# Expert block: deeper software pipeline that runs across token-group boundaries, with the last group peeled out of the tensor, scalar and vector loops

A Trainium2 kernel in raw Bass, reviewed for correctness before it was run.

## The reference

~~~python
import numpy as np
import jax
import jax.numpy as jnp
def _softmax(x, axis=-1):
    return jax.nn.softmax(x, axis=axis)
def _gelu(x):
    return jax.nn.gelu(x, approximate=True)
def _silu(x):
    return jax.nn.silu(x)
def _sigmoid(x):
    return jax.nn.sigmoid(x)
def _layernorm(x, axis=-1, eps=1e-05):
    m = jnp.mean(x, axis=axis, keepdims=True)
    v = jnp.var(x, axis=axis, keepdims=True)
    return (x - m) / jnp.sqrt(v + eps)
def _scatter_add(tgt, idx, src, axis=0):
    return tgt.at[idx].add(src)
def _segment_sum(src, seg, n):
    return jax.ops.segment_sum(src, seg, n)
kernel_name = 'mk_hybrid_d1_jaxref_r8_d2dd53'
def setup_inputs(seed: int=0):
    np.random.seed(seed)
    _w = jnp.asarray
    def _L0_attn_a_setup():
        import jax, jax.numpy as jnp
        import numpy as np
        B_, L, D_MODEL = (2, 512, 256)
        H, P, N, G, K = (32, 64, 128, 1, 4)
        EPS = 1e-05
        INTER = H * P
        CONV_DIM = INTER + 2 * G * N
        PROJ = INTER + CONV_DIM + H
        def _silu(x):
            return x * jax.nn.sigmoid(x)
        def _mamba2_mixer(hidden_states, W_in, conv_w, conv_b, dt_bias, A_log, D_param, norm_w, W_out):
            b, l, _ = hidden_states.shape
            proj = jnp.einsum('bld,pd->blp', hidden_states, W_in)
            gate = proj[..., :INTER]
            hBC = proj[..., INTER:INTER + CONV_DIM]
            dt = proj[..., INTER + CONV_DIM:]
            xc = jnp.transpose(hBC, (0, 2, 1))
            conv = jax.lax.conv_general_dilated(xc, conv_w[:, None, :], window_strides=(1,), padding=[(K - 1, 0)], dimension_numbers=('NCH', 'OIH', 'NCH'), feature_group_count=CONV_DIM)
            hBC = _silu(jnp.transpose(conv + conv_b[None, :, None], (0, 2, 1)))
            xs = hBC[..., :INTER].reshape(b, l, H, P)
            Bm = hBC[..., INTER:INTER + G * N].reshape(b, l, G, N)
            Cm = hBC[..., INTER + G * N:].reshape(b, l, G, N)
            Bh = jnp.repeat(Bm, H // G, axis=2)
            Ch = jnp.repeat(Cm, H // G, axis=2)
            dt = jax.nn.softplus(dt + dt_bias)
            A = -jnp.exp(A_log)
            dA = jnp.exp(dt * A)
            def step(h, inp):
                dA_t, dt_t, x_t, B_t, C_t = inp
                u = (dt_t[:, :, None] * x_t)[..., None] * B_t[:, :, None, :]
                h = dA_t[:, :, None, None] * h + u
                y = jnp.einsum('bhpn,bhn->bhp', h, C_t)
                return (h, y)
            tm = lambda a: jnp.moveaxis(a, 1, 0)
            h0 = jnp.zeros((b, H, P, N), hidden_states.dtype)
            _, ys = jax.lax.scan(step, h0, (tm(dA), tm(dt), tm(xs), tm(Bh), tm(Ch)))
            y = jnp.moveaxis(ys, 0, 1) + D_param[None, None, :, None] * xs
            y = y.reshape(b, l, INTER)
            g = y * _silu(gate)
            g = g * jax.lax.rsqrt(jnp.mean(g * g, axis=-1, keepdims=True) + EPS) * norm_w
            return jnp.einsum('bli,di->bld', g, W_out)
        key = jax.random.key(seed)
        ks = jax.random.split(key, 5)
        hidden_states = jax.random.normal(ks[0], (B_, L, D_MODEL), jnp.float32)
        W_in = jax.random.normal(ks[1], (PROJ, D_MODEL), jnp.float32) * 0.02
        conv_w = jax.random.normal(ks[2], (CONV_DIM, K), jnp.float32) * 0.1
        conv_b = jnp.zeros((CONV_DIM,), jnp.float32)
        dt_bias = jnp.ones((H,), jnp.float32)
        A_log = jnp.log(jnp.arange(1, H + 1, dtype=jnp.float32))
        D_param = jnp.ones((H,), jnp.float32)
        norm_w = jnp.ones((INTER,), jnp.float32)
        W_out = jax.random.normal(ks[3], (D_MODEL, INTER), jnp.float32) * 0.02
        return dict(hidden_states=hidden_states, W_in=W_in, conv_w=conv_w, conv_b=conv_b, dt_bias=dt_bias, A_log=A_log, D_param=D_param, norm_w=norm_w, W_out=W_out)
    _L0_attn_a_in = _L0_attn_a_setup()
    def _L0_attn_b_setup():
        import jax, jax.numpy as jnp
        import numpy as np
        B, S, D = (2, 256, 256)
        H = 16
        HD = D // H
        key = jax.random.key(seed)
        k1, k2, k3 = jax.random.split(key, 3)
        x = jax.random.normal(k1, (B, S, D), dtype=jnp.float32)
        w_qkv = jax.random.normal(k2, (D, 3 * D), dtype=jnp.float32) * (1.0 / np.sqrt(D))
        b_qkv = jnp.zeros((3 * D,), dtype=jnp.float32)
        w_out = jax.random.normal(k3, (D, D), dtype=jnp.float32) * (1.0 / np.sqrt(D))
        b_out = jnp.zeros((D,), dtype=jnp.float32)
        return {'x': x, 'w_qkv': w_qkv, 'b_qkv': b_qkv, 'w_out': w_out, 'b_out': b_out}
    _L0_attn_b_in = _L0_attn_b_setup()
    def _L0_ffn_setup():
        import jax, jax.numpy as jnp
        import numpy as np
        HIDDEN = 256
        INTER = 96
        N_EXPERTS = 32
        TOP_K = 8
        key = jax.random.key(seed)
        k = jax.random.split(key, 5)
        s = 1.0 / np.sqrt(HIDDEN)
        return {'hidden_states': jax.random.normal(k[0], (1, 128, HIDDEN), jnp.float32), 'gate_w': jax.random.normal(k[1], (HIDDEN, N_EXPERTS), jnp.float32) * s, 'w_gate': jax.random.normal(k[2], (N_EXPERTS, HIDDEN, INTER), jnp.float32) * s, 'w_up': jax.random.normal(k[3], (N_EXPERTS, HIDDEN, INTER), jnp.float32) * s, 'w_down': jax.random.normal(k[4], (N_EXPERTS, INTER, HIDDEN), jnp.float32) * (1.0 / np.sqrt(INTER))}
    _L0_ffn_in = _L0_ffn_setup()
    _d = {'L0_attn_a_hidden_states': _L0_attn_a_in['hidden_states'], 'L0_attn_a_W_in': _L0_attn_a_in['W_in'], 'L0_attn_a_conv_w': _L0_attn_a_in['conv_w'], 'L0_attn_a_conv_b': _L0_attn_a_in['conv_b'], 'L0_attn_a_dt_bias': _L0_attn_a_in['dt_bias'], 'L0_attn_a_A_log': _L0_attn_a_in['A_log'], 'L0_attn_a_D_param': _L0_attn_a_in['D_param'], 'L0_attn_a_norm_w': _L0_attn_a_in['norm_w'], 'L0_attn_a_W_out': _L0_attn_a_in['W_out'], 'L0_attn_b_w_qkv': _L0_attn_b_in['w_qkv'], 'L0_attn_b_b_qkv': _L0_attn_b_in['b_qkv'], 'L0_attn_b_w_out': _L0_attn_b_in['w_out'], 'L0_attn_b_b_out': _L0_attn_b_in['b_out'], 'L0_ffn_gate_w': _L0_ffn_in['gate_w'], 'L0_ffn_w_gate': _L0_ffn_in['w_gate'], 'L0_ffn_w_up': _L0_ffn_in['w_up'], 'L0_ffn_w_down': _L0_ffn_in['w_down']}
    _x0 = _d['L0_attn_a_hidden_states']
    _d['L0_attn_a_hidden_states'] = jax.random.normal(jax.random.fold_in(jax.random.key(seed), 1), (8, 256, 256), dtype=_x0.dtype)
    del _x0
    return _d
def reference(L0_attn_a_hidden_states, L0_attn_a_W_in, L0_attn_a_conv_w, L0_attn_a_conv_b, L0_attn_a_dt_bias, L0_attn_a_A_log, L0_attn_a_D_param, L0_attn_a_norm_w, L0_attn_a_W_out, L0_attn_b_w_qkv, L0_attn_b_b_qkv, L0_attn_b_w_out, L0_attn_b_b_out, L0_ffn_gate_w, L0_ffn_w_gate, L0_ffn_w_up, L0_ffn_w_down):
    def _L0_attn_a_ref(hidden_states, W_in, conv_w, conv_b, dt_bias, A_log, D_param, norm_w, W_out):
        import jax, jax.numpy as jnp
        import numpy as np
        B_, L, D_MODEL = (2, 512, 256)
        H, P, N, G, K = (32, 64, 128, 1, 4)
        EPS = 1e-05
        INTER = H * P
        CONV_DIM = INTER + 2 * G * N
        PROJ = INTER + CONV_DIM + H
        def _silu(x):
            return x * jax.nn.sigmoid(x)
        def _mamba2_mixer(hidden_states, W_in, conv_w, conv_b, dt_bias, A_log, D_param, norm_w, W_out):
            b, l, _ = hidden_states.shape
            proj = jnp.einsum('bld,pd->blp', hidden_states, W_in)
            gate = proj[..., :INTER]
            hBC = proj[..., INTER:INTER + CONV_DIM]
            dt = proj[..., INTER + CONV_DIM:]
            xc = jnp.transpose(hBC, (0, 2, 1))
            conv = jax.lax.conv_general_dilated(xc, conv_w[:, None, :], window_strides=(1,), padding=[(K - 1, 0)], dimension_numbers=('NCH', 'OIH', 'NCH'), feature_group_count=CONV_DIM)
            hBC = _silu(jnp.transpose(conv + conv_b[None, :, None], (0, 2, 1)))
            xs = hBC[..., :INTER].reshape(b, l, H, P)
            Bm = hBC[..., INTER:INTER + G * N].reshape(b, l, G, N)
            Cm = hBC[..., INTER + G * N:].reshape(b, l, G, N)
            Bh = jnp.repeat(Bm, H // G, axis=2)
            Ch = jnp.repeat(Cm, H // G, axis=2)
            dt = jax.nn.softplus(dt + dt_bias)
            A = -jnp.exp(A_log)
            dA = jnp.exp(dt * A)
            def step(h, inp):
                dA_t, dt_t, x_t, B_t, C_t = inp
                u = (dt_t[:, :, None] * x_t)[..., None] * B_t[:, :, None, :]
                h = dA_t[:, :, None, None] * h + u
                y = jnp.einsum('bhpn,bhn->bhp', h, C_t)
                return (h, y)
            tm = lambda a: jnp.moveaxis(a, 1, 0)
            h0 = jnp.zeros((b, H, P, N), hidden_states.dtype)
            _, ys = jax.lax.scan(step, h0, (tm(dA), tm(dt), tm(xs), tm(Bh), tm(Ch)))
            y = jnp.moveaxis(ys, 0, 1) + D_param[None, None, :, None] * xs
            y = y.reshape(b, l, INTER)
            g = y * _silu(gate)
            g = g * jax.lax.rsqrt(jnp.mean(g * g, axis=-1, keepdims=True) + EPS) * norm_w
            return jnp.einsum('bli,di->bld', g, W_out)
        return _mamba2_mixer(hidden_states, W_in, conv_w, conv_b, dt_bias, A_log, D_param, norm_w, W_out)
    def _L0_attn_b_ref(x, w_qkv, b_qkv, w_out, b_out):
        import jax, jax.numpy as jnp
        import numpy as np
        B, S, D = (2, 256, 256)
        H = 16
        HD = D // H
        batch, seq_len, channels = x.shape
        qkv = x @ w_qkv + b_qkv
        q, k, v = jnp.split(qkv, 3, axis=-1)
        def heads(t):
            return t.reshape(batch, seq_len, H, HD).transpose(0, 2, 1, 3)
        q, k, v = (heads(q), heads(k), heads(v))
        scale = 1.0 / np.sqrt(HD).astype(np.float32)
        attn = jnp.einsum('bhqd,bhkd->bhqk', q, k) * scale
        causal = jnp.tril(jnp.ones((seq_len, seq_len), dtype=bool))
        attn = jnp.where(causal, attn, -jnp.inf)
        attn = jax.nn.softmax(attn, axis=-1)
        y = jnp.einsum('bhqk,bhkd->bhqd', attn, v)
        y = y.transpose(0, 2, 1, 3).reshape(batch, seq_len, channels)
        return y @ w_out + b_out
    def _L0_ffn_ref(hidden_states, gate_w, w_gate, w_up, w_down):
        import jax, jax.numpy as jnp
        import numpy as np
        HIDDEN = 256
        INTER = 96
        N_EXPERTS = 32
        TOP_K = 8
        B, S, H = hidden_states.shape
        E = gate_w.shape[1]
        x = hidden_states.reshape(-1, H)
        T = x.shape[0]
        K = TOP_K
        P = T * K
        C = 2 * (P // E)
        probs = jax.nn.softmax(x @ gate_w, axis=-1)
        w, sel = jax.lax.top_k(probs, K)
        w = w / jnp.sum(w, axis=-1, keepdims=True)
        flat_e = sel.reshape(-1)
        flat_t = jnp.repeat(jnp.arange(T), K)
        flat_w = w.reshape(-1)
        order = jnp.argsort(flat_e)
        se = flat_e[order]
        start = jnp.searchsorted(se, jnp.arange(E))
        pos = jnp.arange(P) - start[se]
        slot = jnp.where(pos < C, se * C + pos, E * C)
        slot_pair = jnp.full((E * C,), P, dtype=jnp.int32).at[slot].set(order.astype(jnp.int32), mode='drop')
        t_slot = jnp.concatenate([flat_t, jnp.array([T])])[slot_pair]
        w_slot = jnp.concatenate([flat_w, jnp.zeros((1,), flat_w.dtype)])[slot_pair]
        x_pad = jnp.concatenate([x, jnp.zeros((1, H), x.dtype)], axis=0)
        xg = x_pad[t_slot].reshape(E, C, H)
        g = jnp.einsum('ech,ehi->eci', xg, w_gate)
        u = jnp.einsum('ech,ehi->eci', xg, w_up)
        y = jnp.einsum('eci,eih->ech', jax.nn.silu(g) * u, w_down).reshape(E * C, H)
        out = jnp.zeros((T + 1, H), x.dtype).at[t_slot].add(w_slot[:, None] * y)
        return out[:T].reshape(B, S, H)
    x = L0_attn_a_hidden_states
    x = x + _L0_attn_a_ref(_layernorm(x, axis=-1), L0_attn_a_W_in, L0_attn_a_conv_w, L0_attn_a_conv_b, L0_attn_a_dt_bias, L0_attn_a_A_log, L0_attn_a_D_param, L0_attn_a_norm_w, L0_attn_a_W_out)
    x = x + _L0_ffn_ref(_layernorm(x, axis=-1), L0_ffn_gate_w, L0_ffn_w_gate, L0_ffn_w_up, L0_ffn_w_down)
    x = x + _L0_attn_b_ref(_layernorm(x, axis=-1), L0_attn_b_w_qkv, L0_attn_b_b_qkv, L0_attn_b_w_out, L0_attn_b_b_out)
    x = x + _L0_ffn_ref(_layernorm(x, axis=-1), L0_ffn_gate_w, L0_ffn_w_gate, L0_ffn_w_up, L0_ffn_w_down)
    return x
_drawn_inputs = setup_inputs
def setup_inputs(seed=0):
    import zlib
    import numpy as np
    out = dict(_drawn_inputs(seed))
    spreads = {'L0_attn_a_conv_b': (0.0, 0.1),
     'L0_attn_a_dt_bias': (1.0, 0.2),
     'L0_attn_a_D_param': (1.0, 0.2),
     'L0_attn_a_norm_w': (1.0, 0.2),
     'L0_attn_b_b_qkv': (0.0, 0.1),
     'L0_attn_b_b_out': (0.0, 0.1)}
    factors = {}
    for name, (base, spread) in spreads.items():
        noise = np.random.default_rng([zlib.crc32(name.encode()), seed]).standard_normal(out[name].shape)
        drawn = base * np.exp(spread * noise) if base else spread * noise
        out[name] = jnp.asarray(drawn.astype(out[name].dtype))
    for name, factor in factors.items():
        out[name] = (out[name] * factor).astype(out[name].dtype)
    return out
~~~

## The kernel before

This version passed the check below.

Parts that the change does not touch are left out, as marked.

~~~python
from contextlib import ExitStack
import concourse.bass as bass
from concourse import mybir
ALU = mybir.AluOpType
ACT = mybir.ActivationFunctionType
AXX = mybir.AxisListType.X
F32 = mybir.dt.float32
BF16 = mybir.dt.bfloat16
F16 = mybir.dt.float16
I32 = mybir.dt.int32
ds = bass.ds
P = 128
B, L, D = 8, 256, 256
T = B * L
NT = T // P
KD = D // P
TB = L // P
NORM_EPS = 1e-5
H, PH, N, TAPS = 32, 64, 128, 4
INTER = H * PH
CONV = INTER + 2 * N
PROJ = INTER + CONV + H
CT = CONV // P
XT = INTER // P
HG = 8
NHG = H // HG
AH, HD = 16, 16
SCALE = HD ** -0.5
NEG = -1.0e30
E, FI, TOPK = 32, 96, 8
CAP = 2 * (T * TOPK // E)
FT = E * FI // P
GT_TOK = 512
NG = T // GT_TOK
PARTS = 3
X_SCALE = 1024.0
TOP = 2.0 ** 14
PASSES = ((0, 0), (0, 1), (1, 0))
EXPONENT = 0x7F800000
class Core:
    def __init__(self, nc, stack):
        self.nc, self.stack, self.sems = nc, stack, []
    def sb(self, name, shape, dt=F32):
        return self.stack.enter_context(self.nc.sbuf_tensor(name, shape, dt))
    def sem(self, name):
        self.sems.append(self.stack.enter_context(self.nc.semaphore(name)))
# ... lines 47 to 53 left out
def normalise(nc, tag, c, load=None):
    with ExitStack() as inner:
# ... lines 56 to 71 left out
        with nc.Block() as block:
            @block.vector
            def _(dve):
# ... lines 75 to 79 left out
                dve.wait_ge(v, NT)
                dve.tensor_tensor(mean[:, :], st[:, :, 1], st[:, :, 4], ALU.add).then_inc(v, 1)
                dve.tensor_tensor(half[:, :], st[:, :, 1], st[:, :, 4], ALU.subtract).then_inc(v, 1)
                dve.tensor_tensor(var[:, :], st[:, :, 2], st[:, :, 5], ALU.add).then_inc(v, 1)
                dve.wait_ge(v, NT + 3)
                dve.tensor_scalar(mean[:, :], mean[:, :], 0.5, None, ALU.mult).then_inc(v, 1)
                dve.scalar_tensor_tensor(half[:, :], half[:, :], 0.25, half[:, :], ALU.mult, ALU.mult).then_inc(v, 1)
                dve.tensor_scalar(var[:, :], var[:, :], 1.0 / D, NORM_EPS, ALU.mult, ALU.add).then_inc(v, 1)
                dve.wait_ge(v, NT + 6)
                dve.tensor_tensor(var[:, :], var[:, :], half[:, :], ALU.add).then_inc(v, 1)
                dve.wait_ge(v, NT + 7)
                dve.tensor_scalar(var[:, :], var[:, :], X_SCALE ** -2, None, ALU.mult).then_inc(v, 1)
                dve.wait_ge(rstd_ready, 1)
                with dve.Fori(0, NT // 2) as i:
# ... lines 94 to 98 left out
                    for j in range(2):
                        dve.wait_ge(high, 2 * i + j + 1)
                        tok = ds((2 * i + j) * P, P)
                        dve.tensor_tensor(c.xT[:, 1, :, tok], banks[j][:, 0:D].rearrange("p (k t) -> p k t", k=KD),
                                          c.xT[:, 0, :, tok], ALU.subtract).then_inc(copied, 1)
            @block.gpsimd
            def _(pool):
# ... lines 106 to 120 left out
            def _(act):
                with act.Fori(0, NT // 2) as i:
                    for j in range(2):
                        act.wait_ge(turned, 2 * i + j + 3)
                        act.activation(c.xT[:, 0, :, ds((2 * i + j) * P, P)],
                                       banks[j][:, 0:D].rearrange("p (k t) -> p k t", k=KD), ACT.Copy).then_inc(high, 1)
        ph.retire()
def split_weights(nc, tag, c, jobs):
    nj = len(jobs)
    scale, unscale = c.sb(tag + "_scale", [P, nj]), c.sb(tag + "_unscale", [P, nj])
    with ExitStack() as inner:
# ... lines 132 to 137 left out
        CH = 1536
        pieces = [(i, a, min(a + CH, parts.shape[2])) for i, (_, _, parts) in enumerate(jobs)
                  for a in range(0, parts.shape[2], CH)]
        with nc.Block() as block:
# ... lines 142 to 150 left out
            def _(dve):
                for i in range(nj):
                    dve.wait_ge(loaded[i], 16)
                    dve.reduce_max(mx[:, i:i + 1], raw[i][:, :], axis=AXX, apply_absolute_value=True).then_inc(max_ready, 1)
                dve.wait_ge(most_ready, 1)
                dve.tensor_scalar(most[:, :], most[:, :], 1e-30, None, ALU.max).then_inc(floor_ready, 1)
# ... lines 157 to 161 left out
                dve.wait_ge(inverse_ready, 1)
                dve.reciprocal(scale[:, :], unscale[:, :]).then_inc(scale_ready, 1)
                for n, (i, a, b) in enumerate(pieces):
                    dve.wait_ge(high_ready, n + 1)
# ... lines 166 to 168 left out
            def _(act):
                act.wait_ge(scale_ready, 1)
                for i, a, b in pieces:
                    act.activation(jobs[i][2][:, 0, a:b], raw[i][:, a:b], ACT.Copy, scale=scale[:, i:i + 1]).then_inc(high_ready, 1)
        p.retire()
    return scale, unscale
def split_matmul(pe, out, w, x, start=True):
    for n, (i, j) in enumerate(PASSES):
        for k in range(KD):
# ... lines 178 to 180 left out
def mixer(nc, c, w):
    with ExitStack() as outer:
# ... lines 183 to 194 left out
        cum_parts = nc.dram_tensor("cum_parts", [PARTS, H, T], BF16, kind="Internal").ap()
        ncum_parts = nc.dram_tensor("neg_cum_parts", [PARTS, H, T], BF16, kind="Internal").ap()
        with ExitStack() as inner:
# ... lines 198 to 212 left out
            with nc.Block() as block:
# ... lines 214 to 232 left out
                def _(pe):
                    for q in range(T // 512):
                        split_matmul(pe, banks[q][0:H, :], lambda i, k: w_in[:, i, k, PROJ - H:PROJ],
                                     lambda i, k: c.xT[:, i, k, q * 512:(q + 1) * 512]).then_inc(dt_proj, 1)
                    pe.wait_ge(dt_ready, 1)
                    for t in range(NT):
# ... lines 239 to 241 left out
                def _(act):
# ... lines 243 to 248 left out
                    act.wait_ge(dt_turned, 1)
                    act.activation(dt_tok[:, :, :], banks[7][:, :].rearrange("p (t h) -> p t h", h=H), ACT.Copy).then_inc(dt_copied, 1)
                    for i in range(PARTS):
                        act.wait_ge(part_ready, i + 1)
                        act.activation(npart[i][:, :], part[i][:, :], ACT.Copy, scale=-1.0).then_inc(npart_ready, 1)
                @block.vector
                def _(dve):
# ... lines 256 to 260 left out
                    for q in range(T // 512):
                        dve.wait_ge(dt_proj, q + 1)
                        dve.tensor_scalar(z[:, q * 512:(q + 1) * 512], banks[q][0:H, :], undo[0:H, 0:1], dtb[:, 0:1],
                                          ALU.mult, ALU.add).then_inc(z_ready, 1)
                    dve.wait_ge(z_ready, 4)
                    dve.scalar_tensor_tensor(e[:, :], z[:, :], -1.0, z[:, :], ALU.mult, ALU.min).then_inc(nabs_ready, 1)
                    dve.wait_ge(exp_ready, 1)
                    dve.tensor_scalar(u[:, :], e[:, :], 1.0, None, ALU.add).then_inc(u_ready, 1)
                    dve.wait_ge(ln_ready, 1)
                    dve.tensor_scalar(a[:, :], u[:, :], -1.0, None, ALU.add).then_inc(less_ready, 1)
                    dve.wait_ge(less_ready, 1)
                    dve.scalar_tensor_tensor(r[:, :], a[:, :], 0.0, a[:, :], ALU.is_equal, ALU.add).then_inc(safe_ready, 1)
                    dve.scalar_tensor_tensor(dt[:, :], a[:, :], 0.0, e[:, :], ALU.is_equal, ALU.mult).then_inc(tiny_ready, 1)
                    dve.wait_ge(safe_ready, 1)
# ... lines 275 to 280 left out
                    dve.wait_ge(tiny_ready, 1)
                    dve.tensor_tensor(lg[:, :], lg[:, :], dt[:, :], ALU.add).then_inc(sum_ready, 1)
                    dve.wait_ge(sum_ready, 1)
                    dve.scalar_tensor_tensor(dt[:, :], z[:, :], 0.0, lg[:, :], ALU.max, ALU.add).then_inc(dt_ready, 1)
                    dve.wait_ge(dt_ready, 1)
                    dve.wait_ge(a_ready, 2)
# ... lines 287 to 291 left out
                    for b in range(B):
                        dve.tensor_tensor_scan(z[:, b * L:(b + 1) * L], ones[:, :], a[:, b * L:(b + 1) * L], 0.0,
                                               ALU.mult, ALU.add).then_inc(cum_ready, 1)
                    dve.wait_ge(cum_ready, B)
                    for i in range(PARTS):
# ... lines 297 to 306 left out
def mixer_loop(nc, c, w_in, w_out, nrm_w, conv_w, conv_b, d_row, dt_tok, loaded_in, loaded_out, cum_parts, ncum_parts, undo, p):
    OFF_X, OFF_B = INTER, 2 * INTER
    PAIRS = [(XT, XT + 1)] + [(2 * i, 2 * i + 1) for i in range(XT // 2)]
    NP = len(PAIRS)
    GU = TB * INTER // 512
    XU = TB * XT // 4
    EU = 3 * H // 4
    TR = EU // 3
    ES = 6
# ... lines 316 to 346 left out
    GR, GD, XT_D, TD, XD, ER, XP, YD, YA, OR, XA, SQ = 1, 1, 1, 2, 2, 12, 2, 2, 1, 2, 1, 2
    with nc.Block() as block:
        @block.sync
        def _(sp):
            with sp.Fori(0, B) as b:
                for g in range(NHG):
                    sp.wait_ge(consts, 3)
                    sp.wait_ge(e_ready, EU * b + 6 * g - 6 + ER)
                    sp.dma_start(rrow[0:2 * PARTS:2, g % 2, :, :],
                                 cum_parts[:, g * HG:(g + 1) * HG, ds(b * L, L)]).then_inc(rows[g % 2], 16)
                    sp.dma_start(lrow[1:2 * PARTS:2, g % 2, :, :],
                                 ncum_parts[:, g * HG:(g + 1) * HG, ds(b * L, L)]).then_inc(rows[g % 2], 16)
        @block.tensor
        def _(pe):
# ... lines 361 to 365 left out
            with pe.Fori(0, B) as b:
                for u, pr in enumerate(PAIRS):
# ... lines 368 to 375 left out
                    mm.then_inc(pair_ready, 1)
                pe.wait_ge(silu_done, NP * b + 1)
                pe.wait_ge(turn_done, XU * b + TD)
                pe.matmul(bank[6][:, 0:L], cv[:, XT, 0:P], cv[:, XT + 1, :], start=True, stop=True)
                pe.matmul(bank[6][:, L:L + P], cv[:, XT, P:L], cv[:, XT + 1, P:L], start=True, stop=True).then_inc(g_ready, 1)
                for g in range(GU):
                    t, n = divmod(g, GU // TB)
# ... lines 383 to 387 left out
                    split_matmul(pe, bank[u % 2][:, :], lambda i, k: c.xT[:, i, k, ds(b * L + t * P, P)],
                                 lambda i, k: w_in[:, i, k, n * 512:(n + 1) * 512]).then_inc(gate_ready, 1)
                for v in range(XU):
                    t, q = divmod(v, XU // TB)
                    u = NP + GU + v
                    pe.wait_ge(silu_done, NP * b + 2 * q + 3)
                    if v < 2:
                        pe.wait_ge(gate_done, GU * b + GU - 1 + v + GD)
# ... lines 396 to 422 left out
                def outputs(tr):
# ... lines 424 to 426 left out
                    if tr == 0:
                        pe.wait_ge(x_added, TB * b + XA)
                    if tr == 0:
                        pe.wait_ge(xdt_done, XU * (b + 1) + XD)
# ... lines 431 to 465 left out
        def _(act):
# ... lines 467 to 472 left out
            with act.Fori(0, B) as b:
                for u, pr in enumerate(PAIRS + [None]):
# ... lines 475 to 480 left out
                    if u >= 1:
                        q = PAIRS[u - 1]
                        act.wait_ge(conv_done, NP * b + u)
                        act.activation(cv[:, q[0]:q[1] + 1, :], cv[:, q[0]:q[1] + 1, :], ACT.Silu).then_inc(silu_done, 1)
                for g in range(GU):
                    t, n = divmod(g, GU // TB)
                    act.wait_ge(gate_ready, GU * b + g + 1 + GR)
                    act.activation(gate[:, t, n * 512:(n + 1) * 512], bank[(NP + g) % 2][:, :], ACT.Silu,
                                   scale=undo[:, 0:1]).then_inc(gate_done, 1)
                for v in range(XU):
                    act.wait_ge(xturn_ready, XU * b + v + 1)
                    act.wait_ge(xdt_done, XU * b + v - 1 + XD)
                    act.activation(stage[:, v % 2, :], bank[(NP + GU + v) % 2][:, :], ACT.Copy).then_inc(xturn_done, 1)
                def squares(g):
                    for t in range(TB):
# ... lines 496 to 507 left out
                for v in range(XU):
# ... lines 509 to 512 left out
                    act.activation(gT[:, t, 4 * q:4 * q + 4, :], bank[6 + v % 2][:, :].rearrange("p (a t) -> p a t", a=4),
                                   ACT.Copy).then_inc(turn_done, 1)
        @block.gpsimd
        def _(pool):
# ... lines 517 to 525 left out
            with pool.Fori(0, B) as b:
# ... lines 527 to 539 left out
                for g in range(NHG):
                    pool.wait_ge(y_added, NHG * b + g + 1 + YA)
                    pool.wait_ge(gate_done, GU * (b + 1) + GD)
                    for t in range(TB):
                        part = slice(g * 512, (g + 1) * 512)
                        pool.tensor_tensor(yg[:, t, part], yg[:, t, part], gate[:, t, part], ALU.mult).then_inc(gated, 1)
                pool.wait_ge(ms_ready, b + 1)
                pool.tensor_tensor(rs[:, :], ms[:, :], expo[:, :], ALU.pow).then_inc(rs_ready, 1)
        @block.vector
        def _(dve):
            dve.sem_inc(y_added, YA)
            dve.sem_inc(x_added, XA)
            with dve.Fori(0, B) as b:
                for u, pr in enumerate(PAIRS):
                    dve.wait_ge(tap_done, NP * b + u + 1)
                    for k in range(TAPS - 1):
# ... lines 556 to 558 left out
                        for j, ch in enumerate(pr):
                            ins = dve.scalar_tensor_tensor(
                                cv[:, ch, back:L], bank[u % 2][:, j * L:(j + 1) * L - back],
                                conv_w[:, ch, TAPS - 1 - back:TAPS - back], cv[:, ch, back:L], ALU.mult, ALU.add)
                        ins.then_inc(tap_dve if k < TAPS - 2 else conv_done, 1)
                dve.wait_ge(g_ready, b + 1)
                dve.tensor_copy(gsb[:, :], bank[6][:, 0:3 * P]).then_inc(g_done, 1)
# ... lines 566 to 589 left out
                dve.wait_ge(ss_ready, b + 1)
                dve.tensor_scalar(ms[:, :], ms[:, :], 1.0 / INTER, NORM_EPS, ALU.mult, ALU.add).then_inc(ms_ready, 1)
                dve.wait_ge(rs_ready, b + 1)
                for t in range(TB):
                    dve.wait_ge(out_ready, TB * b + t + 1 + OR)
                    xt = c.x[:, ds(TB * b + t, 1), :].rearrange("p a d -> p (a d)")
                    ins = dve.scalar_tensor_tensor(xt, bank[4 + t][:, 0:D], rs[:, t:t + 1], xt, ALU.mult, ALU.add)
                    ins.then_inc(x_added, 1)
    p.retire()
def route(nc, c, tag, wT, w_router, undo_router, hidden_scale):
    with ExitStack() as inner:
        p = Core(nc, inner)
        sb, sem = (lambda n, *r: p.sb(f"{tag}_{n}", *r)), (lambda n: p.sem(f"{tag}_r_{n}"))
        bank = c.bank
        lgT = sb("lgT", [E, T])
# ... lines 605 to 609 left out
        (lg_ready, lgT_ready, turned, max_ready, sub_ready, exp_ready, sum_ready, inv_ready, prob_ready, best_ready,
         rest_ready, pick_ready, pickb_ready, wsum_ready, winv_ready, w_ready, pos_ready, kept_ready, part_ready,
         left_ready, wide_ready, w_turned, done) = (sem(n) for n in (
             "lg", "lgT", "turned", "max", "sub", "exp", "sum", "inv", "prob", "best", "rest", "pick", "pickb",
             "wsum", "winv", "w", "pos", "kept", "part", "left", "wide", "w_turned", "done"))
        wide = lambda t2: t2[:, :].unsqueeze(2).broadcast_to([P, NT, E])
        with nc.Block() as block:
            @block.tensor
            def _(pe):
                for q in range(T // 512):
                    split_matmul(pe, bank[q][0:E, :], lambda i, k: w_router[:, i, k, :],
                                 lambda i, k: c.xT[:, i, k, q * 512:(q + 1) * 512]).then_inc(lg_ready, 1)
                for t in range(NT):
                    if t % 4 == 0:
# ... lines 624 to 626 left out
                pe.wait_ge(pickb_ready, 1)
                pe.matmul(bank[5][:, :], c.earlier[:, :], pickb[:, :, :], start=True, stop=True)
                for t in range(NT - 1):
                    mm = pe.matmul(bank[5][:, (t + 1) * E:], c.onesb[:, :],
                                   pickb[:, t:t + 1, :].broadcast_to([P, NT - 1 - t, E]),
                                   start=False, stop=True, skip_group_check=True)
                mm.then_inc(pos_ready, 1)
                pe.wait_ge(wide_ready, 1)
                for t in range(NT):
                    mm = pe.transpose(bank[t // 4][0:PARTS * E, (t % 4) * P:(t % 4 + 1) * P],
# ... lines 637 to 640 left out
            def _(act):
                for q in range(T // 512):
                    act.wait_ge(lg_ready, q + 1)
                    act.activation(lgT[:, q * 512:(q + 1) * 512], bank[q][0:E, :], ACT.Copy,
                                   scale=undo_router[0:E, 0:1]).then_inc(lgT_ready, 1)
                act.wait_ge(sub_ready, 1)
                act.activation(lg[:, :, :], lg[:, :, :], ACT.Exp).then_inc(exp_ready, 1)
                act.wait_ge(part_ready, PARTS)
                act.activation(partsf[:, :, :, :], parts[:, :, :, :], ACT.Copy).then_inc(wide_ready, 1)
                for q in range(4):
                    act.wait_ge(w_turned, q + 1)
                    act.activation(wT[:, q * 512:(q + 1) * 512], bank[q][0:PARTS * E, :], ACT.Copy).then_inc(done, 1)
            @block.vector
            def _(dve):
                logits = bank[4][:, :].rearrange("p (t e) -> p t e", e=E)
                dve.wait_ge(turned, 1)
                dve.reduce_max(top[:, :], logits, axis=AXX).then_inc(max_ready, 1)
                dve.wait_ge(max_ready, 1)
                dve.tensor_tensor(lg[:, :, :], logits, wide(top), ALU.subtract).then_inc(sub_ready, 1)
                dve.wait_ge(exp_ready, 1)
                dve.reduce_sum(tot[:, :], lg[:, :, :], axis=AXX).then_inc(sum_ready, 1)
                dve.wait_ge(sum_ready, 1)
                dve.reciprocal(inv[:, :], tot[:, :]).then_inc(inv_ready, 1)
                dve.wait_ge(inv_ready, 1)
                dve.tensor_tensor(lg[:, :, :], lg[:, :, :], wide(inv), ALU.mult).then_inc(prob_ready, 1)
                dve.wait_ge(prob_ready, 1)
                for t in range(NT):
                    dve.max(best[:, t, :], lg[:, t, :]).then_inc(best_ready, 1)
                for t in range(NT):
                    dve.wait_ge(best_ready, t + 1)
                    dve.match_replace(out=rest[:, t, :], in_to_replace=best[:, t, :], in_values=lg[:, t, :], imm_value=-1.0).then_inc(rest_ready, 1)
                dve.wait_ge(rest_ready, NT)
                dve.tensor_scalar(pickb[:, :, :], rest[:, :, :], 0.0, None, ALU.is_lt).then_inc(pickb_ready, 1)
                dve.tensor_scalar(pick[:, :, :], rest[:, :, :], 0.0, None, ALU.is_lt).then_inc(pick_ready, 1)
                dve.reduce_sum(tot[:, :], best[:, :, :], axis=AXX).then_inc(wsum_ready, 1)
                dve.wait_ge(wsum_ready, 1)
                dve.reciprocal(inv[:, :], tot[:, :]).then_inc(winv_ready, 1)
                dve.wait_ge(winv_ready, 1)
                dve.wait_ge(pick_ready, 1)
                dve.tensor_tensor(lg[:, :, :], lg[:, :, :], wide(inv), ALU.mult).then_inc(w_ready, 1)
                dve.wait_ge(w_ready, 1)
                dve.scalar_tensor_tensor(lg[:, :, :], lg[:, :, :], hidden_scale, pick[:, :, :], ALU.mult, ALU.mult).then_inc(w_ready, 1)
                dve.wait_ge(w_ready, 2)
                dve.wait_ge(pos_ready, 1)
                dve.scalar_tensor_tensor(lg[:, :, :], bank[5][:, :].rearrange("p (t e) -> p t e", e=E), float(CAP),
                                         lg[:, :, :], ALU.is_lt, ALU.mult).then_inc(kept_ready, 1)
                dve.wait_ge(kept_ready, 1)
                for i in range(PARTS):
                    dve.tensor_copy(parts[:, :, i, :], lg[:, :, :]).then_inc(part_ready, 1)
                    if i < PARTS - 1:
                        dve.wait_ge(part_ready, i + 1)
                        dve.tensor_tensor(lg[:, :, :], lg[:, :, :], parts[:, :, i, :], ALU.subtract).then_inc(left_ready, 1)
                        dve.wait_ge(left_ready, i + 1)
        p.retire()
def experts(nc, c, tag, w_gate, w_up, w_down, w_router, k):
    with ExitStack() as inner:
        p = Core(nc, inner)
        wT = p.sb(tag + "_wT", [PARTS * E, T], BF16)
        route(nc, c, tag, wT, w_router, k["router"], k["hidden"])
        bank = c.bank
        NS = 3
        act_g = p.sb(tag + "_act", [P, NS, GT_TOK])
        hid = p.sb(tag + "_hid", [P, NS, 2, GT_TOK], F16)
        (gate_ready, up_ready, wide_ready, silu_done, prod_done, full_done, high_done, hid_done, hid_used, x_added) = (
            p.sem(f"{tag}_{n}") for n in ("gate", "up", "wide", "silu", "prod", "full", "high", "hid", "hid_used", "x_added"))
        SD, PD, FD, HU, XA = 2, 2, 2, NS, 1
        with nc.Block() as block:
            @block.tensor
            def _(pe):
                pe.sem_inc(hid_used, HU)
                with pe.Fori(0, NG) as g:
                    def up(j):
                        tok = ds(g * GT_TOK, GT_TOK)
                        pe.wait_ge(silu_done, FT * g + j - 1 + SD)
                        split_matmul(pe, bank[j % 2][:, :], lambda i, k: w_gate[:, i, k, j * P:(j + 1) * P],
                                     lambda i, k: c.xT[:, i, k, tok]).then_inc(gate_ready, 1)
                        pe.wait_ge(prod_done, FT * g + j - 1 + PD)
                        split_matmul(pe, bank[2 + j % 2][:, :], lambda i, k: w_up[:, i, k, j * P:(j + 1) * P],
                                     lambda i, k: c.xT[:, i, k, tok]).then_inc(up_ready, 1)
                        pe.wait_ge(full_done, FT * g + j - 1 + FD)
                        pe.matmul(bank[4 + j % 2][:, :], c.spread[:, j * P:(j + 1) * P], wT[:, tok],
                                  start=True, stop=True).then_inc(wide_ready, 1)
                    def down(j):
                        if j == 0:
                            pe.wait_ge(x_added, g + XA)
                        pe.wait_ge(hid_done, FT * g + j + 1)
                        for t in range(GT_TOK // P):
                            for n, (iw, ih) in enumerate(PASSES):
                                mm = pe.matmul(bank[6 + t // 2][:, (t % 2) * D:(t % 2 + 1) * D],
                                               hid[:, j % NS, ih, t * P:(t + 1) * P], w_down[:, iw, j, :],
                                               start=(j == 0 and n == 0 and t % 2 == 0), stop=(j == FT - 1 and n == 2),
                                               skip_group_check=True)
                        mm.then_inc(hid_used, 1)
                    up(0)
                    for j in range(FT):
                        if j + 1 < FT:
                            up(j + 1)
                        down(j)
            @block.scalar
            def _(act):
                act.sem_inc(silu_done, SD)
                with act.Fori(0, NG) as g:
                    def silu(j):
                        act.wait_ge(gate_ready, FT * g + j + 1)
                        if j >= NS:
                            act.wait_ge(hid_done, FT * g + j - NS + 1)
                        else:
                            act.wait_ge(x_added, g + XA)
                        act.activation(act_g[:, j % NS, :], bank[j % 2][:, :], ACT.Silu, scale=k["gate"]).then_inc(silu_done, 1)
                    silu(0)
                    for j in range(FT):
                        if j + 1 < FT:
                            silu(j + 1)
                        act.wait_ge(full_done, FT * g + j + 1 + FD)
                        act.wait_ge(hid_used, FT * g + j - NS + 1 + HU)
                        act.activation(hid[:, j % NS, 0, :], act_g[:, j % NS, :], ACT.Copy).then_inc(high_done, 1)
            @block.gpsimd
            def _(pool):
                with pool.Fori(0, NG) as g:
                    for j in range(FT):
                        pool.wait_ge(high_done, FT * g + j + 1)
                        pool.tensor_tensor(hid[:, j % NS, 1, :], act_g[:, j % NS, :], hid[:, j % NS, 0, :], ALU.subtract).then_inc(hid_done, 1)
            @block.vector
            def _(dve):
                dve.sem_inc(prod_done, PD)
                dve.sem_inc(full_done, FD)
                dve.sem_inc(x_added, XA)
                with dve.Fori(0, NG) as g:
                    def product(j):
                        dve.wait_ge(silu_done, FT * g + j + 1 + SD)
                        dve.wait_ge(up_ready, FT * g + j + 1)
                        dve.tensor_tensor(act_g[:, j % NS, :], act_g[:, j % NS, :], bank[2 + j % 2][:, :], ALU.mult).then_inc(prod_done, 1)
                    def weigh(j):
                        dve.wait_ge(prod_done, FT * g + j + 1 + PD)
                        dve.wait_ge(wide_ready, FT * g + j + 1)
                        dve.tensor_tensor(act_g[:, j % NS, :], act_g[:, j % NS, :], bank[4 + j % 2][:, :], ALU.mult).then_inc(full_done, 1)
                    for j in range(FT):
                        product(j)
                        weigh(j)
                    dve.wait_ge(hid_used, FT * (g + 1) + HU)
                    for t in range(GT_TOK // P):
                        xt = c.x[:, ds(GT_TOK // P * g + t, 1), :].rearrange("p a d -> p (a d)")
                        ins = dve.scalar_tensor_tensor(xt, bank[6 + t // 2][:, (t % 2) * D:(t % 2 + 1) * D], k["out"], xt,
                                                       ALU.mult, ALU.add)
                    ins.then_inc(x_added, 1)
        p.retire()
def attention(nc, c, w, wqkv, undo):
    with ExitStack() as inner:
        p = Core(nc, inner)
        sb, sem = (lambda n, *r: p.sb("at_" + n, *r)), (lambda n: p.sem("at_" + n))
        wo = sb("wo", [P, KD, D])
        wqk, wv = (wqkv[:, :, :, a:b] for a, b in ((0, 2 * D), (2 * D, 3 * D)))
        bqk, bv, bo = sb("bqk", [P, 4]), sb("bv", [P, D]), sb("bo", [1, D])
        rmask = sb("rmask", [P, 8])
        ones = sb("ones", [1, P])
        q_sb, k_sb = sb("q", [P, 2, L]), sb("k", [P, 2, L])
        kz = sb("kz", [P, 2, 8, L])
        v_sb = sb("v", [P, TB, D])
        NU = 12
        UNITS = [(0, 4 * i, 4) for i in range(4)] + [(1, 2 * i, 2) for i in range(8)]
        NPS = 3
        pr = sb("probs", [P, NPS, 512])
        pT = sb("probsT", [P, NPS, 512])
        mx, nb = sb("mx", [P, TB, AH]), sb("nb", [P, TB, AH])
        den, rden = sb("den", [P, TB, AH]), sb("rden", [P, TB, AH])
        y, yT = sb("y", [P, TB, D]), sb("yT", [P, KD, L])
        bank = c.bank
        loaded = sem("loaded")
        (ones_ready, xb_ready, qk_ready, qk_done, kz_done, v_ready, v_done, s_ready, max_done, nb_done, exp_done,
         pT_ready, pT_done, y_ready, inv_done, y_done, yT_ready, yT_done, out_ready, x_added) = (sem(n) for n in (
             "ones", "xb", "qk", "qk_done", "kz", "v_ready", "v_done", "s", "max", "nb", "exp",
             "pT_ready", "pT_done", "y_ready", "inv", "y_done", "yT_ready", "yT_done", "out", "x_added"))
        OUT, XA, PTD, PTR, ED, YD, SR, QK, VR, YR = 1, 1, 2, 3, 2, 1, 1, 1, 1, 3
        with nc.Block() as block:
            @block.sync
            def _(sp):
                for dst, src in ((wo, w["wo"]), (bqk, w["bqk"]), (bv, w["bv"].partition_broadcast(P)), (bo, w["bo"]), (rmask, w["rmask"])):
                    sp.dma_start(dst[:], src).then_inc(loaded, 16)
            @block.gpsimd
            def _(pool):
                pool.memset(ones[:, :], 1.0).then_inc(ones_ready, 1)
                pool.wait_ge(loaded, 80)
                with pool.Fori(0, B) as b:
                    pool.wait_ge(qk_done, 2 * b + 2)
                    pool.wait_ge(s_ready, NU * b + SR)
                    for i in range(2):
                        pool.tensor_tensor(kz[:, i, :, :], k_sb[:, i:i + 1, :].broadcast_to([P, 8, L]),
                                           rmask[:, :].unsqueeze(2).broadcast_to([P, 8, L]), ALU.mult).then_inc(kz_done, 1)
            @block.tensor
            def _(pe):
                pe.sem_inc(v_ready, VR)
                pe.sem_inc(s_ready, SR)
                pe.sem_inc(out_ready, OUT)
                pe.sem_inc(y_ready, YR)
                pe.wait_ge(loaded, 80)
                pe.wait_ge(ones_ready, 1)
                with pe.Fori(0, B) as b:
                    for i in range(2):
                        pe.wait_ge(x_added, TB * b + XA)
                        for j in range(2):
                            o = (2 * i + j) * P
                            mm = split_matmul(pe, bank[i][:, j * L:(j + 1) * L], lambda i, k: wqk[:, i, k, o:o + P],
                                              lambda i, k: c.xT[:, i, k, ds(b * L, L)])
                        mm.then_inc(qk_ready, 1)
                    for t in range(TB):
                        pe.wait_ge(qk_done, 2 * b + t + 1)
                        split_matmul(pe, bank[t][:, 0:D], lambda i, k: c.xT[:, i, k, ds(b * L + t * P, P)],
                                     lambda i, k: wv[:, i, k, :]).then_inc(v_ready, 1)
                    pe.wait_ge(kz_done, 2 * b + 2)
                    def scores(u):
# ... lines 851 to 854 left out
                        pe.matmul(bk[:, :], q_sb[:, h // 8, t * P:(t + 1) * P], kz[:, h // 8, h % 8:h % 8 + n, 0:w_],
                                  start=True, stop=True, skip_group_check=True)
                        diag = bk[:, :].rearrange("p (j l) -> p j l", l=w_)[:, :, t * P:w_]
                        pe.matmul(diag, c.identb[:, :], c.after[:, :].unsqueeze(1).broadcast_to([P, n, P]),
                                  start=False, stop=True, skip_group_check=True).then_inc(s_ready, 1)
                    def turn(u):
                        pe.wait_ge(exp_done, NU * b + u + 1 + ED)
# ... lines 862 to 893 left out
                    for t in range(TB):
                        pe.wait_ge(v_done, TB * (b + 1))
                        pe.matmul(bank[t][:, 0:D], ones[:, :], bo[:, :], start=True, stop=False)
                        for k in range(KD):
                            mm = pe.matmul(bank[t][:, 0:D], yT[:, k, t * P:(t + 1) * P], wo[:, k, :], start=False, stop=(k == KD - 1))
                        mm.then_inc(out_ready, 1)
            @block.scalar
            def _(act):
                act.sem_inc(exp_done, ED)
                act.wait_ge(loaded, 80)
                with act.Fori(0, B) as b:
# ... lines 905 to 918 left out
                    act.activation(yT[:, :, :].rearrange("p k (t c) -> p k t c", t=TB),
                                   bank[7][:, :].rearrange("p (t k c) -> p k t c", t=TB, k=KD), ACT.Copy).then_inc(yT_done, 1)
            @block.vector
            def _(dve):
# ... lines 923 to 927 left out
                with dve.Fori(0, B) as b:
# ... lines 929 to 946 left out
                    for t in range(TB):
                        dve.wait_ge(v_ready, TB * b + t + 1 + VR)
                        dve.scalar_tensor_tensor(v_sb[:, t, :], bank[t][:, 0:D], undo, bv[:, :], ALU.mult, ALU.add).then_inc(v_done, 1)
                    maxima(0)
                    maxima(1)
# ... lines 952 to 959 left out
                    for t in range(TB):
                        xt = c.x[:, ds(TB * b + t, 1), :].rearrange("p a d -> p (a d)")
                        dve.tensor_tensor(xt, xt, bank[t][:, 0:D], ALU.add).then_inc(x_added, 1)
        p.retire()
def expert_constants(nc, c, m, a, scale, unscale):
    undo, hidden, out, both = m.sb("undo_x", [P, 5]), m.sb("hidden_scale", [P, 1]), m.sb("out_scale", [P, 1]), m.sb("gate_up", [P, 1])
    power, folded = m.sb("hidden_power", [P, 1]), m.sb("hidden_folded", [P, 1])
    undo_ready, both_ready, power_ready, inverse_ready, folded_ready, loaded = (
        m.sem("ec_" + n) for n in ("undo", "both", "power", "inverse", "folded", "loaded"))
    with nc.Block() as block:
        @block.sync
        def _(sp):
            sp.dma_start(c.spread[:, :], a["spread"]).then_inc(loaded, 16)
            sp.wait_ge(loaded, 16)
        @block.vector
# ... lines 975 to 987 left out
def build(nc, a, out):
    with ExitStack() as stack:
        c = Core(nc, stack)
        c.bank = [stack.enter_context(nc.psum_tensor(f"bank{i}", [P, 512], F32)) for i in range(8)]
# ... lines 992 to 1040 left out
STOP = 4
def kernel(**inputs):
# ... lines 1043 to 1052 left out
    arrays = {
# ... lines 1054 to 1068 left out
        "spread": np.tile(np.repeat(np.eye(E), FI, axis=1), (PARTS, 1)).astype(bf),
# ... lines 1070 to 1082 left out
    a = {n: nc.dram_tensor("in_" + n, v.shape, mb.dt.from_np(v.dtype), kind="ExternalInput").ap() for n, v in arrays.items()}
    out = nc.dram_tensor("out", (T, D), F32, kind="ExternalOutput").ap()
# ... lines 1085 to 1088 left out
~~~

## The change

The expert stage used to drain at the end of each 512-token group, because the first activations of a group waited for the previous group's output to be added to x. This version lets the tensor engine issue the gate, up and weight-spread matmuls two tiles ahead, including the first two tiles of the next group. Staging grows from three slots to four, and `hid_done` gets an initial credit so that slot reuse follows one running count over all groups. Tensor, scalar and vector engines loop over NG - 1 groups and finish the last one in unrolled code.

~~~diff
--- before.py
+++ after.py
@@ -697,66 +697,79 @@
         p = Core(nc, inner)
         wT = p.sb(tag + "_wT", [PARTS * E, T], BF16)
         route(nc, c, tag, wT, w_router, k["router"], k["hidden"])
         bank = c.bank
-        NS = 3
+        NS, AHEAD = 4, 2
         act_g = p.sb(tag + "_act", [P, NS, GT_TOK])
         hid = p.sb(tag + "_hid", [P, NS, 2, GT_TOK], F16)
         (gate_ready, up_ready, wide_ready, silu_done, prod_done, full_done, high_done, hid_done, hid_used, x_added) = (
             p.sem(f"{tag}_{n}") for n in ("gate", "up", "wide", "silu", "prod", "full", "high", "hid", "hid_used", "x_added"))
-        SD, PD, FD, HU, XA = 2, 2, 2, NS, 1
+        SD, PD, FD, HD_, HU, XA = 2, 2, 2, NS, NS, 1
         with nc.Block() as block:
             @block.tensor
             def _(pe):
                 pe.sem_inc(hid_used, HU)
-                with pe.Fori(0, NG) as g:
-                    def up(j):
-                        tok = ds(g * GT_TOK, GT_TOK)
-                        pe.wait_ge(silu_done, FT * g + j - 1 + SD)
-                        split_matmul(pe, bank[j % 2][:, :], lambda i, k: w_gate[:, i, k, j * P:(j + 1) * P],
-                                     lambda i, k: c.xT[:, i, k, tok]).then_inc(gate_ready, 1)
-                        pe.wait_ge(prod_done, FT * g + j - 1 + PD)
-                        split_matmul(pe, bank[2 + j % 2][:, :], lambda i, k: w_up[:, i, k, j * P:(j + 1) * P],
-                                     lambda i, k: c.xT[:, i, k, tok]).then_inc(up_ready, 1)
-                        pe.wait_ge(full_done, FT * g + j - 1 + FD)
-                        pe.matmul(bank[4 + j % 2][:, :], c.spread[:, j * P:(j + 1) * P], wT[:, tok],
-                                  start=True, stop=True).then_inc(wide_ready, 1)
-                    def down(j):
-                        if j == 0:
-                            pe.wait_ge(x_added, g + XA)
-                        pe.wait_ge(hid_done, FT * g + j + 1)
-                        for t in range(GT_TOK // P):
-                            for n, (iw, ih) in enumerate(PASSES):
-                                mm = pe.matmul(bank[6 + t // 2][:, (t % 2) * D:(t % 2 + 1) * D],
-                                               hid[:, j % NS, ih, t * P:(t + 1) * P], w_down[:, iw, j, :],
-                                               start=(j == 0 and n == 0 and t % 2 == 0), stop=(j == FT - 1 and n == 2),
-                                               skip_group_check=True)
-                        mm.then_inc(hid_used, 1)
-                    up(0)
+                def up(g, j):
+                    tok = ds(g * GT_TOK, GT_TOK)
+                    pe.wait_ge(silu_done, FT * g + j - 1 + SD)
+                    split_matmul(pe, bank[j % 2][:, :], lambda i, k: w_gate[:, i, k, j * P:(j + 1) * P],
+                                 lambda i, k: c.xT[:, i, k, tok]).then_inc(gate_ready, 1)
+                    pe.wait_ge(prod_done, FT * g + j - 1 + PD)
+                    split_matmul(pe, bank[2 + j % 2][:, :], lambda i, k: w_up[:, i, k, j * P:(j + 1) * P],
+                                 lambda i, k: c.xT[:, i, k, tok]).then_inc(up_ready, 1)
+                    pe.wait_ge(full_done, FT * g + j - 1 + FD)
+                    pe.matmul(bank[4 + j % 2][:, :], c.spread[:, j * P:(j + 1) * P], wT[:, tok],
+                              start=True, stop=True).then_inc(wide_ready, 1)
+                def down(g, j):
+                    if j == 0:
+                        pe.wait_ge(x_added, g + XA)
+                    pe.wait_ge(hid_done, FT * g + j + 1 + HD_)
+                    for t in range(GT_TOK // P):
+                        for n, (iw, ih) in enumerate(PASSES):
+                            mm = pe.matmul(bank[6 + t // 2][:, (t % 2) * D:(t % 2 + 1) * D],
+                                           hid[:, j % NS, ih, t * P:(t + 1) * P], w_down[:, iw, j, :],
+                                           start=(j == 0 and n == 0 and t % 2 == 0), stop=(j == FT - 1 and n == 2),
+                                           skip_group_check=True)
+                    mm.then_inc(hid_used, 1)
+                for j in range(AHEAD):
+                    up(0, j)
+                with pe.Fori(0, NG - 1) as g:
                     for j in range(FT):
-                        if j + 1 < FT:
-                            up(j + 1)
-                        down(j)
+                        if j + AHEAD < FT:
+                            up(g, j + AHEAD)
+                        else:
+                            up(g + 1, j + AHEAD - FT)
+                        down(g, j)
+                for j in range(FT):
+                    if j + AHEAD < FT:
+                        up(NG - 1, j + AHEAD)
+                    down(NG - 1, j)
             @block.scalar
             def _(act):
                 act.sem_inc(silu_done, SD)
-                with act.Fori(0, NG) as g:
-                    def silu(j):
-                        act.wait_ge(gate_ready, FT * g + j + 1)
-                        if j >= NS:
-                            act.wait_ge(hid_done, FT * g + j - NS + 1)
-                        else:
-                            act.wait_ge(x_added, g + XA)
-                        act.activation(act_g[:, j % NS, :], bank[j % 2][:, :], ACT.Silu, scale=k["gate"]).then_inc(silu_done, 1)
-                    silu(0)
+                def silu(g, j):
+                    act.wait_ge(gate_ready, FT * g + j + 1)
+                    act.wait_ge(hid_done, FT * g + j - NS + 1 + HD_)
+                    act.activation(act_g[:, j % NS, :], bank[j % 2][:, :], ACT.Silu, scale=k["gate"]).then_inc(silu_done, 1)
+                def high(g, j):
+                    act.wait_ge(full_done, FT * g + j + 1 + FD)
+                    act.wait_ge(hid_used, FT * g + j - NS + 1 + HU)
+                    act.activation(hid[:, j % NS, 0, :], act_g[:, j % NS, :], ACT.Copy).then_inc(high_done, 1)
+                silu(0, 0)
+                with act.Fori(0, NG - 1) as g:
                     for j in range(FT):
                         if j + 1 < FT:
-                            silu(j + 1)
-                        act.wait_ge(full_done, FT * g + j + 1 + FD)
-                        act.wait_ge(hid_used, FT * g + j - NS + 1 + HU)
-                        act.activation(hid[:, j % NS, 0, :], act_g[:, j % NS, :], ACT.Copy).then_inc(high_done, 1)
+                            silu(g, j + 1)
+                        else:
+                            silu(g + 1, 0)
+                        high(g, j)
+                for j in range(FT):
+                    if j + 1 < FT:
+                        silu(NG - 1, j + 1)
+                    high(NG - 1, j)
             @block.gpsimd
             def _(pool):
+                pool.sem_inc(hid_done, HD_)
                 with pool.Fori(0, NG) as g:
                     for j in range(FT):
                         pool.wait_ge(high_done, FT * g + j + 1)
                         pool.tensor_tensor(hid[:, j % NS, 1, :], act_g[:, j % NS, :], hid[:, j % NS, 0, :], ALU.subtract).then_inc(hid_done, 1)
@@ -764,26 +777,33 @@
             def _(dve):
                 dve.sem_inc(prod_done, PD)
                 dve.sem_inc(full_done, FD)
                 dve.sem_inc(x_added, XA)
-                with dve.Fori(0, NG) as g:
-                    def product(j):
-                        dve.wait_ge(silu_done, FT * g + j + 1 + SD)
-                        dve.wait_ge(up_ready, FT * g + j + 1)
-                        dve.tensor_tensor(act_g[:, j % NS, :], act_g[:, j % NS, :], bank[2 + j % 2][:, :], ALU.mult).then_inc(prod_done, 1)
-                    def weigh(j):
-                        dve.wait_ge(prod_done, FT * g + j + 1 + PD)
-                        dve.wait_ge(wide_ready, FT * g + j + 1)
-                        dve.tensor_tensor(act_g[:, j % NS, :], act_g[:, j % NS, :], bank[4 + j % 2][:, :], ALU.mult).then_inc(full_done, 1)
-                    for j in range(FT):
-                        product(j)
-                        weigh(j)
+                def product(g, j):
+                    dve.wait_ge(silu_done, FT * g + j + 1 + SD)
+                    dve.wait_ge(up_ready, FT * g + j + 1)
+                    dve.tensor_tensor(act_g[:, j % NS, :], act_g[:, j % NS, :], bank[2 + j % 2][:, :], ALU.mult).then_inc(prod_done, 1)
+                    dve.wait_ge(prod_done, FT * g + j + 1 + PD)
+                    dve.wait_ge(wide_ready, FT * g + j + 1)
+                    dve.tensor_tensor(act_g[:, j % NS, :], act_g[:, j % NS, :], bank[4 + j % 2][:, :], ALU.mult).then_inc(full_done, 1)
+                def add(g):
                     dve.wait_ge(hid_used, FT * (g + 1) + HU)
                     for t in range(GT_TOK // P):
                         xt = c.x[:, ds(GT_TOK // P * g + t, 1), :].rearrange("p a d -> p (a d)")
                         ins = dve.scalar_tensor_tensor(xt, bank[6 + t // 2][:, (t % 2) * D:(t % 2 + 1) * D], k["out"], xt,
                                                        ALU.mult, ALU.add)
                     ins.then_inc(x_added, 1)
+                for j in range(AHEAD):
+                    product(0, j)
+                with dve.Fori(0, NG - 1) as g:
+                    for j in range(AHEAD, FT):
+                        product(g, j)
+                    for j in range(AHEAD):
+                        product(g + 1, j)
+                    add(g)
+                for j in range(AHEAD, FT):
+                    product(NG - 1, j)
+                add(NG - 1)
         p.retire()
 def attention(nc, c, w, wqkv, undo):
     with ExitStack() as inner:
         p = Core(nc, inner)
~~~

## The check

The check is the build for the chip, then a run in the instruction-level simulator with its race detector on. The run must end, and the outputs must be finite and agree with the reference within bounds. The ways it can end:

A. it passes
B. a data race: two accesses to the same memory (SBUF, PSUM or DRAM) that nothing orders, a PSUM bank conflict among them
C. a semaphore race: a wait that different increments can meet, or an increment or clear that is not ordered with a wait and can change what the wait sees
D. deadlock or hang: instructions wait on each other for ever, whether the build finds the cycle, the simulator stops, or the run times out
E. NaN or inf turns up in an output or on the way
F. wrong values: finite, but they differ from the reference by more than the check allows
G. a read of memory that was never written or still holds another tile's data, or an access out of bounds
H. the build refuses the kernel: no space, an operand or instruction that the hardware rules do not allow, or a check of the builder such as low-precision accumulation
I. the chip stops the program with an error

## The review, before the run

Constants: FT = 32·96/128 = 24, NG = 2048/512 = 4, NS = 4, AHEAD = 2. FT is divisible by 4 and by 2, so `j % NS` and `j % 2` continue without a jump from tile 23 of one group to tile 0 of the next. One running index n = 24g + j therefore describes every slot and bank.

**Instruction counts.**
- `up` is 2 + 3·24 + 22 = 96.
- `down` is 72 + 24 = 96.
- `silu` is 1 + 72 + 23 = 96, and `high` is 72 + 24 = 96.
- `product` is 2 + 3·(22 + 2) + 22 = 96.
- Pool runs 4·24 = 96, and `add` runs 3 + 1 = 4.

All agree.

**`act_g` slots, the riskiest change.** The old guard for j < NS was `act.wait_ge(x_added, g + XA)`, and it is gone. The new guard is `act.wait_ge(hid_done, FT * g + j - NS + 1 + HD_)` with HD_ = 4. For n = 0..3 it asks for 1..4, which the pool's initial credit meets. For n = 4 it asks for 5, so the subtraction of tile 0 has finished. That subtraction followed `high_done`, which followed `full_done`, so every earlier access to the slot is ordered. For tile 0 of group 1 it asks for 25, so tile 20 is done, which is the right slot.

**`hid` slots.** `high` waits for `hid_used` ≥ n + 1, where the base is 4, so `down(n-4)` has finished. Pool writes the low half only after `high_done`. `down` reads after `hid_done` ≥ n + 1 + HD_, and the new credit is included in that wait. Both consumers of `hid_done` were shifted.

**PSUM banks 0–5.** `up(n)` waits for n - 1 + 2 on `silu_done`, `prod_done` and `full_done`, so the reader of tile n - 2 has left each bank. The two prologue calls ask for at most 2, which is the credit.

**Banks 6–7.** `down(g, 0)` still waits for `x_added` ≥ g + 1. `add(g)` waits for `hid_used` ≥ 24(g+1) + 4, which is the last `down` of the group. The start flags are unchanged: t = 0 and t = 2 clear their bank, and t = 1 and t = 3 then overwrite.

**Deadlock at the group boundary, the place that deserves the least trust.**
- Vector runs the next group's products 0 and 1 before `add(g)`.
- Tensor order is `up(g+1,0)`, `down(g,22)`, `up(g+1,1)`, `down(g,23)`, `up(g+1,2)`, `down(g+1,0)`.
- Scalar order is `silu(g+1,0)`, `high(g,23)`, `silu(g+1,1)`, `high(g+1,0)`.
- `up(g+1,1)` needs only tile 23's `silu` and product.
- Product (g+1,1) needs `silu(g+1,1)`, which follows `high(g,23)`, and that needs tile 23's full product and `down(g,19)`.
- `add(g)` then needs `down(g,23)`, which is issued before the tensor engine blocks on `x_added`.
- `up(g+1,2)` needs only product (g+1,0), which precedes `add(g)`.

There is no cycle. If AHEAD on the vector side exceeded that on the tensor side there would be one, but both are 2.

**Steady state.** `up(j+2)` needs tile j's full product. `down(j)` needs `high(j)`, which comes straight after `silu(j+1)`, and `up(j+1)` was already issued. This is safe.

**Semaphore sources.** `hid_done` is raised by Pool alone, credit first and then in order. The credits SD, PD, FD and XA are unchanged, and each semaphore has one incrementing engine.

**Space.** `act_g` and `hid` grow from 6 to 8 KiB per partition each. They are allocated after `route` has released its scratch, where `lgT` (8 KiB), `lg`, `rest`, `pick`, `parts` and `partsf` together exceed the 16 KiB needed.

**Indices.** `(g + 1) * GT_TOK` reaches 1536 + 512 = 2048 at g = 2, in bounds. Compound loop expressions already occur, such as `ds((2 * i + j) * P, P)`. `ds` now also takes plain integers in the peeled code, a small builder risk, and the tensor engine keeps two dynamic bases per loop.

**Numerics.** The operations and the accumulation order per tile are the same. `up` reads `c.xT`, which `add` does not touch, so running ahead reads no stale data.

Chances: A 91, B 2, C 1, D 2, E 0.5, F 1, G 0.5, H 1.5, I 0.5.

Forecast: A.

## The result

The version passed the check.

## Which parts matter

Each of these was run through the same check:

- the change without its part at lines 711 to 738 (from `with pe.Fori(0, NG) as g:`) of the kernel before: read memory that it had not written, or went out of bounds ("RuntimeError: Attempt to read data for sbuf tensor e1_hid (id: 106) accessed memory that's potentially conflicting with /   - e1_lg (line 44, ")
- the change without its part at lines 742 to 759 (from `with act.Fori(0, NG) as g:`) of the kernel before: deadlocked ("DeadlockException: Deadlock detected! / simulate(): machine quiescent with 30 timeline(s) still parked — deadlock: /   core 0 I-2875: parked on DeviceAcquire { device: Engine { engine: PE, component: WAIT_STAGE }, role: OTHER, parts: DeviceParts { mask: 65535, mode: 0 } }")

## Why

The change replaces per-group handover with one running tile index, n = 24g + j. NS = 4 and the bank parity divide 24, so slots and banks do not jump at a group boundary.

**The `hid_done` credit and its readers.** Pool now raises `pool.sem_inc(hid_done, HD_)`, which is 4, before any work. A wait that means "tile n is finished" must therefore carry the same 4. `down` has it: `pe.wait_ge(hid_done, FT * g + j + 1 + HD_)`.

The run with the old tensor-engine part shows what happens without it. That part waits for `FT * g + j + 1`, so tile 0 asks for 1, which the credit alone meets. `down` can then read `hid` before scalar and Pool have written it. The simulator stopped on a read of `e1_hid` in memory conflicting with `e1_lg`, a `route` buffer. The message names no tile.

**The removed `x_added` guard in `silu`.** Vector order is `product(g + 1, j)` for j = 0 and 1, then `add(g)`. On scalar, the old part has `act.wait_ge(x_added, g + XA)` in front of `silu(0)` of each group.

For group 1 that wait asks for 2, which `add(0)` supplies. `add(0)` stands behind product (1,0) on vector. Product (1,0) waits for `silu_done` ≥ 24 + 1 + 2 = 27, which is the blocked `silu`. So each engine waits for the other.

The run with the old scalar part deadlocked, but that part reaches line 759 and so also left out `pool.sem_inc(hid_done, HD_)`: it does not show this cycle, which follows from reading. Its message shows a parked PE instruction and names no semaphore. Without that credit PE already stops in group 0: `down(0,0)` waits for `hid_done` ≥ 5, and only three tiles have been issued before it.

In the new code `silu` waits for `hid_done` ≥ 24g + j + 1 instead. For group 1, tile 0 that is 25: Pool has finished tile 20, the earlier user of the slot. Nothing in that chain needs `add(0)`.

**`act_g` and `hid` are covered twice.** Tensor order puts `up(n)` after `down(n-3)`, and `down(n-3)` waits until Pool has finished tile n-3. `gate_ready` for tile n therefore already implies that the tile n-4 slot of `act_g` is free. It also implies that `down(n-4)` has left the `hid` slot. By this reading the slot waits are redundant at this depth; removing them was not run.

**Banks 6 and 7.** Vector does the next group's two products before `add(g)`, yet tensor cannot overwrite the sums. `down(g+1,0)` waits for `x_added` ≥ g + 2, which only `add(g)` brings. `add(g)` waits for the last `down` through `hid_used` ≥ 24(g+1) + 4.

**Credit without its source.** With `HD_` in the waits and no `sem_inc`, `silu(0,0)` would ask for 1 from a Pool that depends on it. This would hang; not run.

**What the evidence leaves open.** Only two parts were left out, each alone. Nothing isolates the vector reordering, NS = 4 or the Pool credit. Whether the change is faster is not shown.

## On a chip

The check counts a PSUM bank conflict as a race, but a simulator pass is not a run on a chip; the Trainium skill's page "PSUM — Partial Sum Buffer" says the hardware does not arbitrate a collision but raises an error, and colliding reads return wrong data. In the printed expert code, apart from first uses, whose waits the initial credits meet, every handover of banks 0 to 7 waits on an increment attached to the matmul, activation or vector instruction itself. No chip run or timing is shown.

## The review in hindsight

The forecast was right, and the decisive step on `hid_done` matches the run with the old tensor-engine part. "Both consumers of `hid_done` were shifted" is the property whose loss on the tensor side produced the read of unwritten `hid`. The boundary trace, with vector running products 0 and 1 "before `add(g)`", is the order that deadlocks when the old `x_added` guard stays in `silu`. The message about `e1_hid` and `e1_lg` also agrees with its claim that the slots are allocated after `route` has released its scratch.

One statement is wrong: "If AHEAD on the vector side exceeded that on the tensor side there would be one". In the tensor loop `up(g, j + AHEAD)` stands before `down(g, j)`. So `up(g+1,2)` is issued before `down(g+1,0)` blocks on `x_added`. Vector could therefore run three products before `add(g)` with tensor at AHEAD = 2, and only a fourth would close a cycle. This follows from reading; not run. The review had the needed order in its own list and did not carry it into that sentence.

It also called the `act_g` slots the riskiest change without noticing that `gate_ready` already implies the slot is free. That is a missed simplification and does not affect the verdict.

## What to carry to other kernels

When a semaphore gains an initial credit, list every wait on it and check that each carries the same offset; one unshifted reader can let its engine run ahead by up to the whole credit. When work of the next group is moved in front of the step that closes the current group, look on the other engines for guards that still wait for that closing step. Check both with real numbers at the first tile and at the first tile of the second group.
